# Latent top-4 attention and ternary gated feed-forward block with layer norms

A Trainium2 kernel in Tile, and a series of changes to it. Each change is traced through the code, then its result is given.

The kernel takes 4096 tokens in eight blocks of 512, each held as four `[128, 512]` tiles of x that are loaded and stored from `nc.sync`. TensorE runs the projections, transposes and expert matmuls into PSUM, VectorE does the statistics and the scaling of the layer norms and the top-4 selection, ScalarE does the exponentials, `Sign`, `Tanh` and most PSUM evacuations of the attention, and GpSimd rounds the weights and computes the norms' `rs`. W_up, W_gate and W_down arrive as twelve raw chunks: `sum_abs` and `scale` give each matrix its scale, and `rounded` and `sign` turn each chunk into a ternary one. While `Experts` of one block runs, `pieces` interleaves the attention of the next block into its steps. Under `tc.manual_schedule()` each engine keeps the order of the code, while tracked tile accesses supply the waits between engines and the release of each slot after a tile's last access.

## The reference

~~~python
import numpy as np
import jax
import jax.numpy as jnp
def _softmax(x, axis=-1):
    return jax.nn.softmax(x, axis=axis)
def _gelu(x):
    return jax.nn.gelu(x, approximate=True)
def _silu(x):
    return jax.nn.silu(x)
def _sigmoid(x):
    return jax.nn.sigmoid(x)
def _layernorm(x, axis=-1, eps=1e-05):
    m = jnp.mean(x, axis=axis, keepdims=True)
    v = jnp.var(x, axis=axis, keepdims=True)
    return (x - m) / jnp.sqrt(v + eps)
def _scatter_add(tgt, idx, src, axis=0):
    return tgt.at[idx].add(src)
def _segment_sum(src, seg, n):
    return jax.ops.segment_sum(src, seg, n)
kernel_name = 'mk_sandwich_d1_jaxref_r4_b2c2d7'
def setup_inputs(seed: int=0):
    np.random.seed(seed)
    _w = jnp.asarray
    def _L0_attn_setup():
        import jax, jax.numpy as jnp
        import numpy as np
        import math
        B, T, D = (4, 1024, 512)
        H = 16
        HD = D // H
        L = 64
        K_TOP = 4
        key = jax.random.key(seed)
        ks = jax.random.split(key, 10)
        lim = 1.0 / math.sqrt(D)
        u = lambda k, shape: jax.random.uniform(k, shape, jnp.float32, -lim, lim)
        return {'hidden_states': jax.random.normal(ks[0], (B, T, D), jnp.float32), 'Wq': u(ks[1], (D, D)), 'bq': u(ks[2], (D,)), 'Wk': u(ks[3], (D, D)), 'bk': u(ks[4], (D,)), 'Wv': u(ks[5], (D, D)), 'bv': u(ks[6], (D,)), 'Wo': u(ks[7], (D, D)), 'bo': u(ks[8], (D,)), 'latent_keys': jax.random.normal(ks[9], (L, D), jnp.float32) * 0.1}
    _L0_attn_in = _L0_attn_setup()
    def _L0_ffn_setup():
        import jax, jax.numpy as jnp
        import numpy as np
        D_MODEL = 512
        D_EXPERT = 2048
        EPS = 1e-08
        def ternary_quant(w):
            scale = jnp.mean(jnp.abs(w)) + EPS
            q = jnp.clip(jnp.round(w / scale), -1.0, 1.0) * scale
            return w + jax.lax.stop_gradient(q - w)
        key = jax.random.key(seed)
        k_x, k_up, k_gate, k_down = jax.random.split(key, 4)
        std_in = 1.0 / np.sqrt(D_MODEL)
        std_exp = 1.0 / np.sqrt(D_EXPERT)
        return {'x': jax.random.normal(k_x, (4, 512, D_MODEL), dtype=jnp.float32), 'W_up': jax.random.normal(k_up, (D_EXPERT, D_MODEL), dtype=jnp.float32) * std_in, 'W_gate': jax.random.normal(k_gate, (D_EXPERT, D_MODEL), dtype=jnp.float32) * std_in, 'W_down': jax.random.normal(k_down, (D_MODEL, D_EXPERT), dtype=jnp.float32) * std_exp}
    _L0_ffn_in = _L0_ffn_setup()
    _d = {'L0_attn_hidden_states': _L0_attn_in['hidden_states'], 'L0_attn_Wq': _L0_attn_in['Wq'], 'L0_attn_bq': _L0_attn_in['bq'], 'L0_attn_Wk': _L0_attn_in['Wk'], 'L0_attn_bk': _L0_attn_in['bk'], 'L0_attn_Wv': _L0_attn_in['Wv'], 'L0_attn_bv': _L0_attn_in['bv'], 'L0_attn_Wo': _L0_attn_in['Wo'], 'L0_attn_bo': _L0_attn_in['bo'], 'L0_attn_latent_keys': _L0_attn_in['latent_keys'], 'L0_ffn_W_up': _L0_ffn_in['W_up'], 'L0_ffn_W_gate': _L0_ffn_in['W_gate'], 'L0_ffn_W_down': _L0_ffn_in['W_down']}
    _x0 = _d['L0_attn_hidden_states']
    _d['L0_attn_hidden_states'] = jax.random.normal(jax.random.fold_in(jax.random.key(seed), 1), (2, 2048, 512), dtype=_x0.dtype)
    del _x0
    return _d
def reference(L0_attn_hidden_states, L0_attn_Wq, L0_attn_bq, L0_attn_Wk, L0_attn_bk, L0_attn_Wv, L0_attn_bv, L0_attn_Wo, L0_attn_bo, L0_attn_latent_keys, L0_ffn_W_up, L0_ffn_W_gate, L0_ffn_W_down):
    def _L0_attn_ref(hidden_states, Wq, bq, Wk, bk, Wv, bv, Wo, bo, latent_keys):
        import jax, jax.numpy as jnp
        import numpy as np
        import math
        B, T, D = (4, 1024, 512)
        H = 16
        HD = D // H
        L = 64
        K_TOP = 4
        b, t, d = hidden_states.shape
        Q = (hidden_states @ Wq.T + bq).reshape(b, t, H, HD).transpose(0, 2, 1, 3)
        K = (hidden_states @ Wk.T + bk).reshape(b, t, H, HD).transpose(0, 2, 1, 3)
        V = (hidden_states @ Wv.T + bv).reshape(b, t, H, HD).transpose(0, 2, 1, 3)
        latent = latent_keys.reshape(L, H, HD)
        attn_logits = jnp.einsum('bhtd,lhd->bhtl', Q, latent) / math.sqrt(HD)
        topk_logits, topk_idx = jax.lax.top_k(attn_logits, K_TOP)
        attn_weights = jax.nn.softmax(topk_logits, axis=-1)
        latent_h = latent.transpose(1, 0, 2)
        selected = latent_h[jnp.arange(H)[None, :, None, None], topk_idx]
        weighted = jnp.einsum('bhtk,bhtkd->bhtd', attn_weights, selected)
        attn_output = (weighted + V).transpose(0, 2, 1, 3).reshape(b, t, d)
        return attn_output @ Wo.T + bo
    def _L0_ffn_ref(x, W_up, W_gate, W_down):
        import jax, jax.numpy as jnp
        import numpy as np
        D_MODEL = 512
        D_EXPERT = 2048
        EPS = 1e-08
        def ternary_quant(w):
            scale = jnp.mean(jnp.abs(w)) + EPS
            q = jnp.clip(jnp.round(w / scale), -1.0, 1.0) * scale
            return w + jax.lax.stop_gradient(q - w)
        wu = ternary_quant(W_up)
        wg = ternary_quant(W_gate)
        wd = ternary_quant(W_down)
        up = jnp.einsum('bsd,ed->bse', x, wu)
        gate = jnp.einsum('bsd,ed->bse', x, wg)
        hidden = jax.nn.silu(up) * gate
        return jnp.einsum('bse,de->bsd', hidden, wd)
    x = L0_attn_hidden_states
    x = x + _layernorm(_L0_attn_ref(_layernorm(x, axis=-1), L0_attn_Wq, L0_attn_bq, L0_attn_Wk, L0_attn_bk, L0_attn_Wv, L0_attn_bv, L0_attn_Wo, L0_attn_bo, L0_attn_latent_keys), axis=-1)
    x = x + _layernorm(_L0_ffn_ref(_layernorm(x, axis=-1), L0_ffn_W_up, L0_ffn_W_gate, L0_ffn_W_down), axis=-1)
    return x
_drawn_inputs = setup_inputs
def setup_inputs(seed=0):
    import zlib
    import numpy as np
    out = dict(_drawn_inputs(seed))
    spreads = {}
    factors = {'L0_attn_bq': 3.303}
    for name, (base, spread) in spreads.items():
        noise = np.random.default_rng([zlib.crc32(name.encode()), seed]).standard_normal(out[name].shape)
        drawn = base * np.exp(spread * noise) if base else spread * noise
        out[name] = jnp.asarray(drawn.astype(out[name].dtype))
    for name, factor in factors.items():
        out[name] = (out[name] * factor).astype(out[name].dtype)
    return out
~~~

## The kernel

This version passes the check below.

~~~python
import math
from contextlib import ExitStack
import concourse.bass as bass
import concourse.tile as tile
from concourse import mybir
from concourse.masks import make_identity
from concourse._compat import with_exitstack
F32 = mybir.dt.float32
F32R = mybir.dt.float32r
AF = mybir.ActivationFunctionType
ALU = mybir.AluOpType
AX = mybir.AxisListType
P = 128
H = 16
HD = 32
L = 64
K_TOP = 4
LN_EPS = 1e-5
QUANT_EPS = 1e-8
MAGIC = 1.5 * 2.0**23
PAD = -3.0e38
TAKEN = -3.2e38
@with_exitstack
def latent_attention_ternary_glu(
    ctx: ExitStack,
    tc: tile.TileContext,
    x_in: bass.AP,
    wqT: bass.AP,
    wvT: bass.AP,
    woT: bass.AP,
    bqv: bass.AP,
    bo: bass.AP,
    latk: bass.AP,
    latv: bass.AP,
    wuT: bass.AP,
    wgT: bass.AP,
    wdT: bass.AP,
    out: bass.AP,
):
    nc = tc.nc
    NT, D = x_in.shape
    E = wuT.shape[1]
    DC = D // P
    EC = E // P
    TB = 512
    TT = TB // P
    NB = NT // TB
    G = 2 * TT
    HP = P // 2
    wpool = ctx.enter_context(tc.tile_pool(name="weights", bufs=1))
    work = ctx.enter_context(tc.tile_pool(name="work", bufs=2))
    small = ctx.enter_context(tc.tile_pool(name="small", bufs=4))
    ps_at = ctx.enter_context(tc.tile_pool(name="ps_at", bufs=2, space=bass.MemoryType.PSUM))
    ps_up = ctx.enter_context(tc.tile_pool(name="ps_up", bufs=1, space=bass.MemoryType.PSUM))
    ps_acc = ctx.enter_context(tc.tile_pool(name="ps_acc", bufs=TT, space=bass.MemoryType.PSUM))
    ctx.enter_context(tc.manual_schedule())
    def at_psum(name):
        return ps_at.tile([P, 512], F32, tag="at", name=name)
    def acc_psum(name):
        return ps_acc.tile([P, D], F32, tag="acc", name=name)
    def transposed(which, b, name, dtype):
        return work.tile([P, DC, TB], dtype, tag=f"{which}{b % 2}", name=name, bufs=1)
    x_tiles = {}
    def load_x(b):
        x_tiles[b] = []
        for t in range(TT):
            xt = work.tile([P, D], F32, tag="x", name=f"x_{b}_{t}", bufs=3 * TT)
            r = b * TB + t * P
            nc.sync.dma_start(out=xt, in_=x_in[r : r + P, :])
            x_tiles[b].append(xt)
    load_x(0)
    wq = wpool.tile([P, DC, D], F32, name="wq")
    wv = wpool.tile([P, DC, D], F32, name="wv")
    wo = wpool.tile([P, DC, D], F32, name="wo")
    bqv_sb = wpool.tile([P, 2, DC], F32, name="bqv_sb")
    bo_sb = wpool.tile([P, D], F32, name="bo_sb")
    lk = wpool.tile([P, DC, 2 * L], F32, name="lk")
    lv = wpool.tile([P, H // 2, HP], F32, name="lv")
    nc.sync.dma_start(out=wq, in_=wqT.rearrange("(c p) n -> p c n", p=P))
    nc.sync.dma_start(out=lk, in_=latk)
    nc.sync.dma_start(out=bqv_sb, in_=bqv)
    CH = E
    hT_0 = transposed("X", 0, "hT_0", F32)
    attnT_0 = transposed("Y", 0, "attnT_0", F32)
    raw = {"u": [], "g": [], "d": []}
    for n, src in (("u", wuT), ("g", wgT)):
        for c in range(DC):
            w = wpool.tile([P, CH], F32, tag="chunk", name=f"raw_{n}_{c}", bufs=3 * DC)
            nc.sync.dma_start(out=w, in_=src[c * P : (c + 1) * P, :])
            raw[n].append(w)
        if n == "u":
            nc.sync.dma_start(out=wv, in_=wvT.rearrange("(c p) n -> p c n", p=P))
            nc.sync.dma_start(out=lv, in_=latv)
            nc.sync.dma_start(out=bo_sb, in_=bo.to_broadcast([P, D]))
    nc.sync.dma_start(out=wo, in_=woT.rearrange("(c p) n -> p c n", p=P))
    for c in range(DC):
        if c < DC - 1:
            w = wpool.tile([P, CH], F32, tag="chunk", name=f"raw_d_{c}", bufs=3 * DC)
        else:
            w = work.tile([P, CH], F32, tag="Y1", name=f"raw_d_{c}", bufs=1)
        nc.sync.dma_start(
            out=w.rearrange("p (c n) -> p c n", n=D),
            in_=wdT[c * E // 4 : (c + 1) * E // 4, :].rearrange("(c p) n -> p c n", p=P),
        )
        raw["d"].append(w)
    junk = work.tile([P, CH], F32, tag="X1", name="junk", bufs=1)
    load_x(1)
    ident = wpool.tile([P, P], F32, name="ident")
    make_identity(nc, ident)
    ones = wpool.tile([P, P], F32, name="ones")
    nc.gpsimd.memset(ones, 1.0)
    minus_half = wpool.tile([P, TT], F32, name="minus_half")
    nc.gpsimd.memset(minus_half, -0.5)
    minus_magic = wpool.tile([P, 1], F32, name="minus_magic")
    nc.gpsimd.memset(minus_magic, -MAGIC)
    tern = {"u": [], "g": [], "d": []}
    scales = {}
    inverses = {}
    sums = {n: wpool.tile([P, DC], F32, name=f"sums_{n}") for n in raw}
    def sum_abs(n, c):
        nc.scalar.activation(junk, raw[n][c], AF.Abs, accum_out=sums[n][:, c : c + 1])
    def scale(n):
        tot = at_psum(f"tot_{n}")
        nc.tensor.matmul(tot[:, :DC], lhsT=ones, rhs=sums[n], start=True, stop=True)
        total = small.tile([P, 1], F32, tag="wtotal", name=f"total_{n}")
        nc.vector.tensor_reduce(total, tot[:, :DC], AX.X, ALU.add)
        sc = wpool.tile([P, 1], F32, name=f"scale_{n}")
        nc.vector.tensor_scalar(sc, total, 1.0 / (P * DC * CH), QUANT_EPS, ALU.mult, ALU.add)
        scales[n] = sc
        inv = wpool.tile([P, 1], F32, name=f"inv_{n}")
        nc.vector.reciprocal(inv, sc)
        inverses[n] = inv
    def rounded(n, c, engine):
        w = raw[n][c]
        engine.tensor_scalar(w, w, inverses[n], MAGIC, ALU.mult, ALU.add)
    def sign(n, c):
        q = wpool.tile([P, CH], F32R, tag="chunk", name=f"tern_{n}_{c}", bufs=3 * DC)
        nc.scalar.activation(q, raw[n][c], AF.Sign, bias=minus_magic)
        tern[n].append(q)
    class Norm:
        def __init__(self, name):
            self.name = name
            self.mv = small.tile([P, TT, 2], F32, tag="mv", name=f"mv_{name}")
            self.rs = small.tile([P, TT], F32, tag="rs", name=f"rs_{name}")
        def stats(self, t, src):
            st = small.tile([P, 6], F32, tag="st", name=f"st_{self.name}_{t}")
            nc.vector.bn_stats(st, src)
            nc.vector.bn_aggr(self.mv[:, t, :], st)
        def rstd(self, lo, hi, scale=None):
            rs = self.rs[:, lo:hi]
            square = 1.0 if scale is None else scale[1]
            nc.gpsimd.tensor_scalar(rs, self.mv[:, lo:hi, 1], square, LN_EPS, ALU.mult, ALU.add)
            nc.gpsimd.tensor_tensor(rs, rs, minus_half[:, : hi - lo], ALU.pow)
            if scale is not None:
                nc.gpsimd.tensor_scalar(rs, rs, scale[0], 0.0, ALU.mult, ALU.add)
        def apply(self, dst, src, t):
            nc.vector.tensor_scalar(
                dst, src, self.mv[:, t, 0:1], self.rs[:, t : t + 1], ALU.subtract, ALU.mult
            )
    def row(name):
        return work.tile([P, D], F32, tag="row", name=name, bufs=4)
    def transpose_row(h, name):
        pt = at_psum(f"pt_{name}")
        for c in range(DC):
            nc.tensor.transpose(pt[:, c * P : (c + 1) * P], h[:, c * P : (c + 1) * P], ident)
        return pt.rearrange("p (c k) -> p c k", k=P)
    class Attention:
        def __init__(self, b, hT=None, attnT=None):
            self.b = b
            self.x = x_tiles[b]
            self.hT = hT
            self.attnT = attnT
            self.norm_a = Norm(f"a{b}")
            self.norm_o = Norm(f"o{b}")
            self.norm_f = Norm(f"f{b}")
            self.rows = {}
            self.qT, self.w, self.top, self.m8, self.left, self.wT, self.pv = ({} for _ in range(7))
            self.po = {}
        def a_stats(self, t):
            self.norm_a.stats(t, self.x[t])
        def a_rstd(self, lo, hi):
            self.norm_a.rstd(lo, hi)
        def a_apply(self, t):
            self.rows["a", t] = row(f"h_a{self.b}_{t}")
            self.norm_a.apply(self.rows["a", t], self.x[t], t)
        def a_trans(self, t, engine=None):
            if self.hT is None:
                self.hT = transposed("X", self.b, f"hT_{self.b}", F32)
            src = transpose_row(self.rows.pop(("a", t)), f"a{self.b}_{t}")
            dst = self.hT[:, :, t * P : (t + 1) * P]
            if engine is nc.vector:
                nc.vector.tensor_copy(dst, src)
            else:
                nc.scalar.copy(dst, src)
        def q(self, c):
            nm = f"{self.b}_{c}"
            pq = at_psum(f"pq_{nm}")
            for k in range(DC):
                nc.tensor.matmul(
                    pq, lhsT=wq[:, k, c * P : (c + 1) * P], rhs=self.hT[:, k, :],
                    start=(k == 0), stop=(k == DC - 1),
                )
            self.qT[c] = work.tile([P, TB], F32, tag="qT", name=f"qT_{nm}", bufs=2)
            nc.scalar.activation(self.qT[c], pq, AF.Identity, bias=bqv_sb[:, 0, c : c + 1])
        def l(self, c):
            qT = self.qT.pop(c)
            pls = [at_psum(f"pl_{self.b}_{c}_{pr}") for pr in range(2)]
            for t in range(TT):
                for pr in range(2):
                    rows = slice(pr * HP, (pr + 1) * HP)
                    nc.tensor.matmul(
                        pls[pr][:, t * P : (t + 1) * P],
                        lhsT=qT[rows, t * P : (t + 1) * P], rhs=lk[rows, c, :],
                        start=True, stop=True, tile_position=(pr * HP, 0),
                    )
            for pr in range(2):
                i = 2 * c + pr
                self.w[i] = work.tile([P, G, L], F32, tag="w", name=f"w_{self.b}_{i}", bufs=4)
                nc.scalar.activation(
                    self.w[i], pls[pr].rearrange("p (g l) -> p g l", l=L), AF.Copy,
                    scale=1.0 / math.sqrt(HD),
                )
        def m(self, i):
            m8 = small.tile([P, G, 8], F32, tag="m8", name=f"m8_{self.b}_{i}", bufs=2)
            self.m8[i] = m8
            for g in range(G):
                nc.vector.max(m8[:, g, :], self.w[i][:, g, :])
            nc.vector.memset(m8[:, :, K_TOP:8], PAD)
        def r(self, i):
            w, m8 = self.w[i], self.m8.pop(i)
            left = work.tile([P, G, L], F32, tag="left", name=f"left_{self.b}_{i}", bufs=1)
            self.left[i] = left
            for g in range(G):
                nc.vector.match_replace(left[:, g, :], m8[:, g, :], w[:, g, :], TAKEN)
            best = m8[:, :, 0:1]
            nc.vector.tensor_tensor(w, w, best.to_broadcast([P, G, L]), ALU.subtract)
            self.top[i] = small.tile([P, G, K_TOP], F32, tag="top", name=f"top_{self.b}_{i}", bufs=2)
            nc.vector.tensor_tensor(
                self.top[i], m8[:, :, 0:K_TOP], best.to_broadcast([P, G, K_TOP]), ALU.subtract
            )
        def e(self, i):
            nc.scalar.activation(self.top[i], self.top[i], AF.Exp)
            nc.scalar.activation(self.w[i], self.w[i], AF.Exp)
        def n(self, i):
            w = self.w[i]
            ri = small.tile([P, G], F32, tag="ri", name=f"ri_{self.b}_{i}")
            nc.vector.tensor_reduce(ri, self.top.pop(i), AX.X, ALU.add)
            nc.vector.reciprocal(ri, ri)
            nc.vector.scalar_tensor_tensor(
                w, self.left.pop(i), TAKEN, w, ALU.is_equal, ALU.mult
            )
            nc.vector.tensor_tensor(
                w, w, ri.rearrange("p (g o) -> p g o", o=1).to_broadcast([P, G, L]), ALU.mult
            )
        def t(self, c):
            nm = f"{self.b}_{c}"
            self.wT[c] = work.tile([P, 2, TB], F32, tag="wT", name=f"wT_{nm}", bufs=1)
            for pr in range(2):
                w = self.w.pop(2 * c + pr)
                pw = at_psum(f"pw_{nm}_{pr}")
                for t in range(TT):
                    nc.tensor.transpose(
                        pw[:, t * P : (t + 1) * P], w[:, 2 * t : 2 * t + 2, :], ident
                    )
                nc.scalar.copy(self.wT[c][:, pr, :], pw)
        def v(self, c):
            if self.attnT is None:
                self.attnT = transposed("Y", self.b, f"attnT_{self.b}", F32)
            self.pv[c] = at_psum(f"pv_{self.b}_{c}")
            for k in range(DC):
                nc.tensor.matmul(
                    self.pv[c], lhsT=wv[:, k, c * P : (c + 1) * P], rhs=self.hT[:, k, :],
                    start=(k == 0), stop=False,
                )
        def y(self, c):
            pv, wT = self.pv.pop(c), self.wT.pop(c)
            for pr in range(2):
                nc.tensor.matmul(
                    pv[pr * HP : (pr + 1) * HP, :], lhsT=lv[:, 2 * c + pr, :], rhs=wT[:, pr, :],
                    start=False, stop=True, tile_position=(0, pr * HP),
                )
            nc.scalar.activation(
                self.attnT[:, c, :], pv, AF.Identity, bias=bqv_sb[:, 1, c : c + 1]
            )
        def o(self, t, chunks=range(DC), psum=at_psum):
            if t not in self.po:
                self.po[t] = psum(f"po_{self.b}_{t}")
            for c in chunks:
                nc.tensor.matmul(
                    self.po[t], lhsT=self.attnT[:, c, t * P : (t + 1) * P], rhs=wo[:, c, :],
                    start=(c == 0), stop=(c == DC - 1),
                )
        def o_bias(self, t):
            o = self.rows["o", t] = row(f"o_{self.b}_{t}")
            nc.vector.tensor_tensor(o, self.po.pop(t), bo_sb, ALU.add)
            self.norm_o.stats(t, o)
        def o_rstd(self, lo, hi):
            self.norm_o.rstd(lo, hi)
        def o_apply(self, t, engine=nc.gpsimd):
            o = self.rows.pop(("o", t))
            self.norm_o.apply(o, o, t)
            engine.tensor_tensor(self.x[t], self.x[t], o, ALU.add)
        def f_stats(self, t):
            self.norm_f.stats(t, self.x[t])
        def f_rstd(self, lo, hi):
            self.norm_f.rstd(lo, hi)
        def f_apply(self, t):
            self.rows["f", t] = row(f"h_f{self.b}_{t}")
            self.norm_f.apply(self.rows["f", t], self.x[t], t)
        def f_alloc(self):
            self.hi = transposed("X", self.b, f"hT_f{self.b}", F32R)
            self.lo = transposed("Y", self.b, f"lT_f{self.b}", F32R)
        def f_trans(self, t):
            src = transpose_row(self.rows.pop(("f", t)), f"f{self.b}_{t}")
            dst = self.hi[:, :, t * P : (t + 1) * P]
            nc.scalar.copy(dst, src)
            nc.vector.tensor_tensor(
                self.lo[:, :, t * P : (t + 1) * P], src, dst.bitcast(F32), ALU.subtract
            )
    class Experts:
        def __init__(self, b, parts):
            self.b = b
            self.parts = parts
            self.pu, self.pg, self.h, self.hid = {}, {}, {}, {}
            self.norm = Norm(f"y{b}")
        def up(self, n, e):
            p = ps_up.tile([P, TB], F32, tag=n, name=f"p{n}_{self.b}_{e}")
            for k in range(DC):
                for i, part in enumerate(self.parts):
                    nc.tensor.matmul(
                        p, lhsT=tern[n][k][:, e * P : (e + 1) * P], rhs=part[:, k, :],
                        start=(k == 0 and i == 0), stop=(k == DC - 1 and i == 1),
                    )
            (self.pu if n == "u" else self.pg)[e] = p
        def tanh(self, e):
            self.h[e] = work.tile([P, TB], F32, tag="hid", name=f"h_{self.b}_{e}", bufs=2)
            nc.scalar.activation(self.h[e], self.pu[e], AF.Tanh, scale=half_u[0])
        def silu(self, e):
            nc.vector.scalar_tensor_tensor(
                self.h[e], self.h[e], 1.0, self.pu.pop(e), ALU.add, ALU.mult
            )
        def gate(self, e):
            nc.vector.tensor_tensor(self.h[e], self.h[e], self.pg.pop(e), ALU.mult)
        def high(self, e):
            hi = work.tile([P, TB], F32R, tag="hid_hi", name=f"hi_{self.b}_{e}", bufs=2)
            nc.scalar.copy(hi, self.h[e])
            self.hid[e] = [hi]
        def low(self, e):
            lo = work.tile([P, TB], F32R, tag="hid_lo", name=f"lo_{self.b}_{e}", bufs=2)
            nc.vector.tensor_tensor(lo, self.h.pop(e), self.hid[e][0].bitcast(F32), ALU.subtract)
            self.hid[e].append(lo)
        def down(self, e):
            if e == 0:
                self.acc = [acc_psum(f"acc_{self.b}_{t}") for t in range(TT)]
            wd = tern["d"][e // DC][:, (e % DC) * D : (e % DC + 1) * D]
            hid = self.hid.pop(e)
            for t in range(TT):
                for i, part in enumerate(hid):
                    nc.tensor.matmul(
                        self.acc[t], lhsT=part[:, t * P : (t + 1) * P], rhs=wd,
                        start=(e == 0 and i == 0), stop=(e == EC - 1 and i == 1),
                    )
        def y_stats(self, t):
            self.norm.stats(t, self.acc[t])
        def y_rstd(self, lo, hi):
            self.norm.rstd(lo, hi, out_scale)
        def y_out(self, t, engine=nc.gpsimd):
            x = x_tiles[self.b][t]
            y = row(f"y_{self.b}_{t}")
            self.norm.apply(y, self.acc[t], t)
            engine.tensor_tensor(x, x, y, ALU.add)
            r = self.b * TB + t * P
            nc.sync.dma_start(out=out[r : r + P, :], in_=x)
    half_u = []
    out_scale = []
    A = Attention(0, hT_0, attnT_0)
    for t in range(TT):
        A.a_stats(t)
        if t % 2:
            A.a_rstd(t - 1, t + 1)
    for t in range(TT):
        A.a_apply(t)
        A.a_trans(t, nc.vector if t % 2 else nc.scalar)
    sum_abs("u", 0)
    sum_abs("u", 1)
    A.q(0)
    A.l(0)
    sum_abs("u", 2)
    A.q(1)
    sum_abs("u", 3)
    A.m(0)
    A.r(0)
    A.e(0)
    for i in range(8):
        c = i // 2
        if i < 7:
            A.m(i + 1)
        A.n(i)
        if i < 7:
            A.r(i + 1)
            A.e(i + 1)
        if i % 2 == 0:
            if c < DC - 1:
                A.l(c + 1)
        else:
            A.t(c)
            if c + 2 < DC:
                A.q(c + 2)
            A.v(c)
            A.y(c)
            for t in range(TT):
                A.o(t, [c], acc_psum)
        if i == 0:
            scale("u")
            half = wpool.tile([P, 1], F32, name="half_u")
            nc.vector.tensor_scalar_mul(half, scales["u"], 0.5)
            half_u.append(half)
            for k in range(DC):
                rounded("u", k, nc.gpsimd)
        elif i == 1:
            sum_abs("g", 0)
            sum_abs("g", 1)
        elif i == 2:
            sign("u", 0)
            sum_abs("g", 2)
        elif i == 3:
            sum_abs("g", 3)
            sign("u", 1)
            scale("g")
            for k in range(DC):
                rounded("g", k, nc.gpsimd)
        elif i == 4:
            sign("u", 2)
            sign("u", 3)
        elif i == 5:
            sign("g", 0)
            sign("g", 1)
        elif i == 6:
            sign("g", 2)
            sum_abs("d", 0)
        else:
            sign("g", 3)
            sum_abs("d", 1)
            sum_abs("d", 2)
            sum_abs("d", 3)
    nxt = Attention(1)
    A.o_bias(0)
    A.o_bias(1)
    A.o_rstd(0, 2)
    A.o_bias(2)
    A.o_bias(3)
    A.o_rstd(2, 4)
    for t in range(TT):
        nxt.a_stats(t)
    nxt.a_rstd(0, 4)
    for t in range(TT):
        A.o_apply(t, nc.vector if t % 2 else nc.gpsimd)
    for t in range(TT):
        A.f_stats(t)
        if t % 2:
            A.f_rstd(t - 1, t + 1)
    A.f_alloc()
    for t in range(TT):
        A.f_apply(t)
    for t in range(TT):
        A.f_trans(t)
    scale("d")
    first = wpool.tile([P, 1], F32, name="out_scale")
    square = wpool.tile([P, 1], F32, name="out_square")
    nc.vector.tensor_scalar(first, half, scales["g"], scales["d"], ALU.mult, ALU.mult)
    nc.vector.tensor_tensor(square, first, first, ALU.mult)
    out_scale.extend((first, square))
    for k in range(DC):
        rounded("d", k, nc.gpsimd)
    def pieces(A, after):
        at = {(e, k): [] for e in range(EC) for k in range(4)}
        def put(e, k, f, *args):
            at[e, k].append(lambda: f(*args))
        put(0, 0, A.a_apply, 0)
        put(0, 0, A.a_apply, 1)
        put(0, 1, A.a_trans, 0)
        put(0, 1, A.a_trans, 1)
        put(0, 1, A.a_apply, 2)
        put(0, 1, A.a_apply, 3)
        put(0, 2, A.a_trans, 2)
        put(0, 2, A.a_trans, 3)
        put(1, 0, A.q, 0)
        put(1, 1, A.l, 0)
        put(2, 0, A.q, 1)
        put(2, 2, A.l, 1)
        put(3, 0, A.q, 2)
        put(4, 0, A.q, 3)
        put(5, 1, A.l, 2)
        put(7, 1, A.l, 3)
        for i in range(8):
            put(2 + i, 0, A.m, i)
            put(2 + i, 2, A.r, i)
            put(3 + i, 3, A.e, i)
            put(3 + i, 1, A.n, i)
        for c in range(DC):
            put(4 + 2 * c, 2, A.t, c)
            put(5 + 2 * c, 0, A.v, c)
            put(5 + 2 * c, 0, A.y, c)
        put(11, 1, A.o, 0)
        put(11, 2, A.o, 1)
        put(11, 2, A.o_bias, 0)
        put(12, 0, A.o, 2)
        put(12, 0, A.o_bias, 1)
        put(12, 0, A.o_rstd, 0, 2)
        put(12, 1, A.o, 3)
        put(12, 1, A.o_bias, 2)
        put(12, 2, A.o_apply, 0)
        put(12, 2, A.o_apply, 1)
        put(12, 2, A.o_bias, 3)
        put(12, 2, A.o_rstd, 2, 4)
        put(13, 0, A.o_apply, 2)
        put(13, 0, A.o_apply, 3)
        put(13, 1, A.f_stats, 0)
        put(13, 1, A.f_stats, 1)
        put(13, 1, A.f_rstd, 0, 2)
        put(13, 2, A.f_stats, 2)
        put(13, 2, A.f_stats, 3)
        put(13, 2, A.f_rstd, 2, 4)
        put(14, 0, A.f_apply, 0)
        put(14, 0, A.f_apply, 1)
        put(14, 1, A.f_alloc)
        put(14, 1, A.f_trans, 0)
        put(14, 1, A.f_trans, 1)
        put(14, 1, A.f_apply, 2)
        put(14, 1, A.f_apply, 3)
        put(15, 0, A.f_trans, 2)
        put(15, 0, A.f_trans, 3)
        if after is not None:
            put(14, 2, after.a_stats, 0)
            put(14, 2, after.a_stats, 1)
            put(15, 1, after.a_stats, 2)
            put(15, 1, after.a_stats, 3)
            put(15, 1, after.a_rstd, 0, 4)
        return at
    prev = None
    for b in range(NB):
        if b > 0:
            A, nxt = nxt, after
        after = None
        F = Experts(b, (A.hi, A.lo))
        at = {}
        for e in range(EC):
            if e == 4 and b + 2 < NB:
                load_x(b + 2)
            if e == 4:
                after = Attention(b + 2) if b + 2 < NB else None
                if b + 1 < NB:
                    later = pieces(nxt, after)
                    at.update({k: v for k, v in later.items() if k[0] >= 4})
            elif e == 0 and b + 1 < NB:
                at.update({k: v for k, v in pieces(nxt, None).items() if k[0] < 4})
            def do(k):
                for f in at.get((e, k), ()):
                    f()
            F.up("u", e)
            do(3)
            F.tanh(e)
            do(0)
            F.silu(e)
            F.up("g", e)
            do(1)
            F.gate(e)
            F.high(e)
            if e > 0:
                F.down(e - 1)
            elif prev is not None:
                prev.down(EC - 1)
            if b == 0 and e < 4:
                sign("d", e)
            do(2)
            if e == 0 and prev is not None:
                for t in range(TT):
                    prev.y_stats(t)
                prev.y_rstd(0, TT)
            if e == 1 and prev is not None:
                for t in range(TT):
                    prev.y_out(t)
            F.low(e)
        prev = F
    prev.down(EC - 1)
    for t in range(TT):
        prev.y_stats(t)
        prev.y_rstd(t, t + 1)
    for t in range(TT):
        prev.y_out(t, nc.vector if t % 2 else nc.gpsimd)
def kernel(**inputs):
    import numpy as np
    import concourse.bacc as bacc
    from concourse.bass_utils import run_bass_kernel_spmd
    a = {k.removeprefix("L0_attn_").removeprefix("L0_ffn_"): np.asarray(v) for k, v in inputs.items()}
    x = a["hidden_states"]
    B, T, D = x.shape
    lat = a["latent_keys"].reshape(L, H, HD)
    latk = np.zeros((P, D // P, 2 * L), lat.dtype)
    latv = np.zeros((P, H // 2, 2 * HD), lat.dtype)
    for h in range(H):
        c, j = divmod(h, P // HD)
        i = h % 2
        latk[j * HD : (j + 1) * HD, c, i * L : (i + 1) * L] = lat[:, h, :].T
        latv[i * L : (i + 1) * L, h // 2, i * HD : (i + 1) * HD] = lat[:, h, :]
    arrays = {
        "x": x.reshape(B * T, D),
        "wqT": a["Wq"].T,
        "wvT": a["Wv"].T,
        "woT": a["Wo"].T,
        "bqv": np.stack([a["bq"].reshape(-1, P).T, a["bv"].reshape(-1, P).T], axis=1),
        "bo": a["bo"].reshape(1, D),
        "latk": latk,
        "latv": latv,
        "wuT": a["W_up"].T,
        "wgT": a["W_gate"].T,
        "wdT": a["W_down"].T,
    }
    arrays = {f"in_{k}": np.ascontiguousarray(v) for k, v in arrays.items()}
    nc = bacc.Bacc("TRN2", target_bir_lowering=False, num_devices=1, dynamic_dma_scratch_size=1024)
    args = [
        nc.dram_tensor(k, v.shape, mybir.dt.from_np(v.dtype), kind="ExternalInput").ap()
        for k, v in arrays.items()
    ]
    args.append(nc.dram_tensor("out_x", (B * T, D), F32, kind="ExternalOutput").ap())
    with tile.TileContext(nc) as tc:
        latent_attention_ternary_glu(tc, *args)
    r = run_bass_kernel_spmd(nc, [arrays], core_ids=[0])
    return r.results[0]["out_x"].reshape(B, T, D)
~~~

## The check

Each version is built for the chip and then run in the instruction-level simulator with its race detector on. The run must end, and the outputs must be finite and agree with the reference within bounds. A version can fail by a data race (a PSUM bank conflict among them), a semaphore race, a deadlock, NaN or inf, wrong values, a read of memory that it has not written, or a refusal by the build. The simulator fills memory that was never written with NaN and refuses most reads of bytes that still belong to an earlier tile. Tile gives a tile its slot at its first write; tiles of one tag take their slots in the order in which the code first writes them, while other ready work may be reordered; a deadlock over slots is found when the kernel is built.

## Change 1, to the kernel above

~~~diff
--- before.py
+++ after.py
@@ -79,6 +79,9 @@
     nc.sync.dma_start(out=wq, in_=wqT.rearrange("(c p) n -> p c n", p=P))
     nc.sync.dma_start(out=lk, in_=latk)
     nc.sync.dma_start(out=bqv_sb, in_=bqv)
+    nc.sync.dma_start(out=wv, in_=wvT.rearrange("(c p) n -> p c n", p=P))
+    nc.sync.dma_start(out=lv, in_=latv)
+    nc.sync.dma_start(out=bo_sb, in_=bo.to_broadcast([P, D]))
     CH = E
     hT_0 = transposed("X", 0, "hT_0", F32)
     attnT_0 = transposed("Y", 0, "attnT_0", F32)
~~~

The change issues the DMA loads of wv, lv and bo_sb right after the bqv_sb load, while the loads of the same three tiles inside the weight loop stay. Two things are to be checked: whether the two DMA writes of each tile are ordered against each other and against the readers in A.v, A.y and A.o_bias, and whether both writes bring in identical bytes.

Both loads of each tile go out on `nc.sync`, the first after `nc.sync.dma_start(out=bqv_sb, in_=bqv)`, the second under `if n == "u":` after the four W_up chunk loads. The Trainium skill, "DMA: Bandwidth & Descriptors", says that a shared queue does not order the writes of two DMAs and that the full completion increment does. The tiles are tracked, so the second load of `wv` is a write after a write on the same bytes and waits for the first one's completion. The matmuls on `wv` in `A.v`, those on `lv` in `A.y` and the add of `bo_sb` in `o_bias` come after both loads in the code, so their read dependency covers the second one. Each tile has one slot in `weights`, and the second load reuses that same tile.

The sources match word for word: `wvT.rearrange("(c p) n -> p c n", p=P)`, `latv` and `bo.to_broadcast([P, D])`. All three are external inputs, so the second write stores the values already there. The readers see the same weights, table and bias.

Verdict: it passes the check.

Result: the version passed the check.

## Change 2, to the kernel above

~~~diff
--- before.py
+++ after.py
@@ -221,7 +221,7 @@
                     scale=1.0 / math.sqrt(HD),
                 )
         def m(self, i):
-            m8 = small.tile([P, G, 8], F32, tag="m8", name=f"m8_{self.b}_{i}", bufs=2)
+            m8 = small.tile([P, G, 8], F32, tag="m8", name=f"m8_{self.b}_{i}")
             self.m8[i] = m8
             for g in range(G):
                 nc.vector.max(m8[:, g, :], self.w[i][:, g, :])
~~~

The change drops bufs=2 from the m8 tile in Attention.m, so the tag takes the small pool's default of four slots. Two things are to be checked: whether SBUF has room for the two additional m8 slots in every partition, and whether each m8 tile keeps its slot until match_replace and both subtractions in Attention.r have read it.

Count bytes per partition, each tile rounded up to 32. `weights` holds wq, wv and wo (24576), twelve `chunk` slots (98304), bo_sb, lk and lv (6144), ident and ones (1024) and fifteen tiles of 32 bytes (480): 130528. `work` holds twelve x slots (24576), X0, X1, Y0 and Y1 (32768), row and w (16384), qT, wT, hid, hid_hi and hid_lo (20480) and left (2048): 96256. Together they take 226784.

The Trainium skill, "SBUF — State Buffer", gives 224 KiB, or 229376 bytes, per partition; `dynamic_dma_scratch_size=1024` takes 1024 of them. At most 1568 bytes remain for `small`. There wtotal, mv, rs, st and ri need 5 × 4 × 32 = 640 and top needs 2 × 128 = 256. An m8 tile is 8 × 8 × 4 = 256 bytes, so two slots made 1408 in all, and four make 1920. 1920 exceeds 1568.

Slot lifetime is in order: m8 is released after `match_replace` and both subtractions in `r`. The pool `small` cannot be placed, so the build stops there.

Verdict: the build refuses it.

Result: the version was refused by the build.

~~~text
ValueError: Not enough space for pool "small" with 1.875 kb per partition, max_allocated=0 in MemoryType.SB. There was 1.375 kb per partition left
  Pool allocated at kernel.py:52
  line 627, in kernel: latent_attention_ternary_glu(tc, *args)
~~~

## Change 3, on top of change 1

~~~diff
--- before.py
+++ after.py
@@ -91,10 +91,6 @@
             w = wpool.tile([P, CH], F32, tag="chunk", name=f"raw_{n}_{c}", bufs=3 * DC)
             nc.sync.dma_start(out=w, in_=src[c * P : (c + 1) * P, :])
             raw[n].append(w)
-        if n == "u":
-            nc.sync.dma_start(out=wv, in_=wvT.rearrange("(c p) n -> p c n", p=P))
-            nc.sync.dma_start(out=lv, in_=latv)
-            nc.sync.dma_start(out=bo_sb, in_=bo.to_broadcast([P, D]))
     nc.sync.dma_start(out=wo, in_=woT.rearrange("(c p) n -> p c n", p=P))
     for c in range(DC):
         if c < DC - 1:
@@ -384,16 +380,16 @@
     for t in range(TT):
         A.a_apply(t)
         A.a_trans(t, nc.vector if t % 2 else nc.scalar)
+    A.q(0)
     sum_abs("u", 0)
+    A.l(0)
     sum_abs("u", 1)
-    A.q(0)
-    A.l(0)
-    sum_abs("u", 2)
     A.q(1)
-    sum_abs("u", 3)
     A.m(0)
     A.r(0)
     A.e(0)
+    sum_abs("u", 2)
+    sum_abs("u", 3)
     for i in range(8):
         c = i // 2
         if i < 7:
~~~

The change removes the weight-loop loads of wv, lv and bo_sb and reorders the first four sum_abs calls on W_up around A.q, A.l and A.e. Two things are to be checked: whether the remaining loads fill wv, lv and bo_sb before their first readers, and whether all four columns of sums["u"] are written before scale("u") reads them and rounded overwrites raw["u"].

The loads that remain follow `nc.sync.dma_start(out=bqv_sb, in_=bqv)` and cover their whole tiles: `wv` as [P, 4, 512], `lv` from `latv`, `bo_sb` from `bo.to_broadcast([P, D])`. Their first readers come much later in the code: `A.v(0)` and `A.y(0)` at i = 1 of the loop, and `A.o_bias(0)` after it. Each reader has a tracked read-after-write dependency on its load and waits for its completion.

The calls now run as `A.q(0)`, chunk 0, `A.l(0)`, chunk 1, `A.q(1)`, `A.m(0)`, `A.r(0)`, `A.e(0)`, chunks 2 and 3. Every call writes its own column through `accum_out=sums[n][:, c : c + 1]`, so columns 0 to 3 are all written before `for i in range(8):` begins. `scale("u")` stands at the end of trip i = 0, and its matmul takes all of `sums[n]` as `rhs`, which makes it wait for the four ScalarE writes. `rounded("u", k, nc.gpsimd)` follows `scale("u")`, reads `inverses["u"]`, and as a write over `raw["u"]` also waits for the `Abs` reads. The four sums come from unmodified chunks.

Verdict: it passes the check.

Result: the version passed the check.

## Change 4, on top of change 3

~~~diff
--- before.py
+++ after.py
@@ -58,8 +58,10 @@
         return ps_at.tile([P, 512], F32, tag="at", name=name)
     def acc_psum(name):
         return ps_acc.tile([P, D], F32, tag="acc", name=name)
-    def transposed(which, b, name, dtype):
-        return work.tile([P, DC, TB], dtype, tag=f"{which}{b % 2}", name=name, bufs=1)
+    def transposed(tag, name, dtype):
+        return work.tile([P, DC, TB], dtype, tag=tag, name=name, bufs=2)
+    def skip(tag, name):
+        transposed(tag, f"skip_{tag}_{name}", F32)
     x_tiles = {}
     def load_x(b):
         x_tiles[b] = []
@@ -83,8 +85,8 @@
     nc.sync.dma_start(out=lv, in_=latv)
     nc.sync.dma_start(out=bo_sb, in_=bo.to_broadcast([P, D]))
     CH = E
-    hT_0 = transposed("X", 0, "hT_0", F32)
-    attnT_0 = transposed("Y", 0, "attnT_0", F32)
+    hT_0 = transposed("X", "hT_0", F32)
+    attnT_0 = transposed("Y", "attnT_0", F32)
     raw = {"u": [], "g": [], "d": []}
     for n, src in (("u", wuT), ("g", wgT)):
         for c in range(DC):
@@ -96,13 +98,13 @@
         if c < DC - 1:
             w = wpool.tile([P, CH], F32, tag="chunk", name=f"raw_d_{c}", bufs=3 * DC)
         else:
-            w = work.tile([P, CH], F32, tag="Y1", name=f"raw_d_{c}", bufs=1)
+            w = work.tile([P, CH], F32, tag="X", name=f"raw_d_{c}", bufs=2)
         nc.sync.dma_start(
             out=w.rearrange("p (c n) -> p c n", n=D),
             in_=wdT[c * E // 4 : (c + 1) * E // 4, :].rearrange("(c p) n -> p c n", p=P),
         )
         raw["d"].append(w)
-    junk = work.tile([P, CH], F32, tag="X1", name="junk", bufs=1)
+    junk = work.tile([P, CH], F32, tag="Y", name="junk", bufs=2)
     load_x(1)
     ident = wpool.tile([P, P], F32, name="ident")
     make_identity(nc, ident)
@@ -184,7 +186,8 @@
             self.norm_a.apply(self.rows["a", t], self.x[t], t)
         def a_trans(self, t, engine=None):
             if self.hT is None:
-                self.hT = transposed("X", self.b, f"hT_{self.b}", F32)
+                self.hT = transposed("X", f"hT_{self.b}", F32)
+                skip("X", self.b)
             src = transpose_row(self.rows.pop(("a", t)), f"a{self.b}_{t}")
             dst = self.hT[:, :, t * P : (t + 1) * P]
             if engine is nc.vector:
@@ -199,7 +202,7 @@
                     pq, lhsT=wq[:, k, c * P : (c + 1) * P], rhs=self.hT[:, k, :],
                     start=(k == 0), stop=(k == DC - 1),
                 )
-            self.qT[c] = work.tile([P, TB], F32, tag="qT", name=f"qT_{nm}", bufs=2)
+            self.qT[c] = work.tile([P, TB], F32, tag="qT", name=f"qT_{nm}", bufs=1)
             nc.scalar.activation(self.qT[c], pq, AF.Identity, bias=bqv_sb[:, 0, c : c + 1])
         def l(self, c):
             qT = self.qT.pop(c)
@@ -220,7 +223,7 @@
                     scale=1.0 / math.sqrt(HD),
                 )
         def m(self, i):
-            m8 = small.tile([P, G, 8], F32, tag="m8", name=f"m8_{self.b}_{i}", bufs=2)
+            m8 = small.tile([P, G, 8], F32, tag="m8", name=f"m8_{self.b}_{i}")
             self.m8[i] = m8
             for g in range(G):
                 nc.vector.max(m8[:, g, :], self.w[i][:, g, :])
@@ -233,7 +236,7 @@
                 nc.vector.match_replace(left[:, g, :], m8[:, g, :], w[:, g, :], TAKEN)
             best = m8[:, :, 0:1]
             nc.vector.tensor_tensor(w, w, best.to_broadcast([P, G, L]), ALU.subtract)
-            self.top[i] = small.tile([P, G, K_TOP], F32, tag="top", name=f"top_{self.b}_{i}", bufs=2)
+            self.top[i] = small.tile([P, G, K_TOP], F32, tag="top", name=f"top_{self.b}_{i}")
             nc.vector.tensor_tensor(
                 self.top[i], m8[:, :, 0:K_TOP], best.to_broadcast([P, G, K_TOP]), ALU.subtract
             )
@@ -264,7 +267,8 @@
                 nc.scalar.copy(self.wT[c][:, pr, :], pw)
         def v(self, c):
             if self.attnT is None:
-                self.attnT = transposed("Y", self.b, f"attnT_{self.b}", F32)
+                self.attnT = transposed("Y", f"attnT_{self.b}", F32)
+                skip("Y", self.b)
             self.pv[c] = at_psum(f"pv_{self.b}_{c}")
             for k in range(DC):
                 nc.tensor.matmul(
@@ -307,8 +311,8 @@
             self.rows["f", t] = row(f"h_f{self.b}_{t}")
             self.norm_f.apply(self.rows["f", t], self.x[t], t)
         def f_alloc(self):
-            self.hi = transposed("X", self.b, f"hT_f{self.b}", F32R)
-            self.lo = transposed("Y", self.b, f"lT_f{self.b}", F32R)
+            self.hi = transposed("X", f"hT_f{self.b}", F32R)
+            self.lo = transposed("Y", f"lT_f{self.b}", F32R)
         def f_trans(self, t):
             src = transpose_row(self.rows.pop(("f", t)), f"f{self.b}_{t}")
             dst = self.hi[:, :, t * P : (t + 1) * P]
~~~

The change merges the X0/X1 and Y0/Y1 tags into two-slot X and Y tags with unwritten skip tiles, exchanges the tags of raw_d_3 and junk, and resizes qT, m8 and top. Two things are to be checked: whether hT_1's X slot is released without work queued behind its first write, and whether A.l(2) can release the single qT slot without work queued behind A.q(3).

Tag `X` has two slots. `raw_d_3` takes one by its DMA, and `hT_0` takes the other, which passes to `hT_f0` after `A.v(3)`. The skip tile is never written and holds nothing. `hT_1` is first written by `nc.scalar.copy(dst, src)` of `a_trans(0)`, in `do(1)` of e = 0. The last reader of `raw_d_3` is `sign("d", 3)` at e = 3, also on ScalarE. Under `tc.manual_schedule()` ScalarE keeps the order of the code, so `sign("d", 3)` sits behind the waiting copy.

`hT_f0` is read by `F.up` through e = 15. On TensorE, `a_trans(0)` and `a_trans(1)` fill both `at` slots with `pt_a1_0` and `pt_a1_1`. `pt_a1_2`, in `do(2)` of e = 0, needs the copy that is waiting, so `F.up("u", 1)` is never reached. Neither `X` holder can be released, and the circle closes.

The single qT slot is a second fault. `q(3)`'s activation at e = 4 waits for `l(2)` at e = 5, while `t(0)` between them needs `at` slots that ScalarE must drain. The `X` circle at e = 0 is met first.

Verdict: it deadlocks.

Result: the version deadlocked.

~~~text
DeadlockException: Deadlock detected!
Tile hT_1_823 (needed by I-830, InstTensorCopy from kernel.py::196) is waiting for a slot of tag 'X' of pool 'work' (bufs=2); all of that tag's slots are held by hT_f0_742, raw_d_3_121.
Tile pt_a1_2_846 (needed by I-847, InstMatmult from kernel.py::166) is waiting for a slot of tag 'at' of pool 'ps_at' (bufs=2); all of that tag's slots are held by pt_a1_0_825, pt_a1_1_831.
If the tiles on a line above must be live at the same time, raise bufs= for their tag or give some of them another tag.
  line 629, in kernel: with tile.TileContext(nc) as tc:
~~~
